# A change to a kernel

A Trainium2 kernel in raw Bass. Each change is traced through the code before it is run; then its result is given, and at the end why.

## The inputs

From the reference program:

~~~python
kernel_name = 'mk_cond_seq_d4_seqx_r4_a5e1bf'
~~~

The reference program's inputs, by name, type and shape:

~~~text
x: float32 [8, 512, 256]
cond_256: float32 [8, 64]
L0_cond_norm_w: float32 [256, 64]
L0_cond_up_w: float32 [2048, 256]
L0_cond_down_w: float32 [256, 1024]
L1_cond_Wd: float32 [128, 256]
L1_cond_bd: float32 [128]
L1_cond_Wu: float32 [256, 128]
L1_cond_bu: float32 [256]
L1_cond_Wdd: float32 [32768, 64]
L1_cond_bdd: float32 [32768]
L1_cond_Wdu: float32 [32768, 64]
L1_cond_bdu: float32 [32768]
L2_cond_attn_gamma_w: float32 [256, 64]
L2_cond_attn_beta_w: float32 [256, 64]
L2_cond_W_q: float32 [256, 256]
L2_cond_W_k: float32 [256, 256]
L2_cond_W_v: float32 [256, 256]
L2_cond_W_o: float32 [256, 256]
L2_cond_attn_alpha_w: float32 [256, 64]
L2_cond_ffn_gamma_w: float32 [256, 64]
L2_cond_ffn_beta_w: float32 [256, 64]
L2_cond_gate_w: float32 [1024, 256]
L2_cond_hidden_w: float32 [1024, 256]
L2_cond_out_w: float32 [256, 1024]
L2_cond_out_b: float32 [256]
L2_cond_ffn_alpha_w: float32 [256, 64]
L3_cond_weight: float32 [256]
L3_cond_bias: float32 [256]
L3_cond_lin_w: float32 [256, 64]
L3_cond_lin_b: float32 [256]
~~~

## The kernel

This version passes the check below. Parts that the changes do not touch are left out, as marked.

~~~python
from contextlib import ExitStack
import concourse.bass as bass
from concourse import mybir
F32 = mybir.dt.float32
F32R = mybir.dt.float32r
BF16 = mybir.dt.bfloat16
ACT = mybir.ActivationFunctionType
ALU = mybir.AluOpType
AX = mybir.AxisListType.X
P = 128
NB, L, D = 8, 512, 256
KD = D // P
C = 64
FF = 1024
KF = FF // P
BN = 128
NH, DH = 16, 16
GH = 4
# ... lines 19 to 26 left out
STORES = 2
# ... lines 28 to 33 left out
(C_NORM, C_GA, C_BA, C_AA, C_GF, C_BF, C_AF, C_LIN) = range(8)
# ... lines 35 to 45 left out
def build(nc, x, xT, condT, cond_w, vec, up_wT, down_wT, gen_w, gen_base, gen_bias,
          wqT, wkT, wvT, woT, gate_wT, hid_wT, out_wT, outT):
    ctx = ExitStack()
    with ctx:
        names = [0]
        def sb(c, name, shape, dt=F32):
            names[0] += 1
            return c.enter_context(nc.sbuf_tensor(f"{name}_{names[0]}", shape, dt))
        def pb(c, name, shape, dt=F32):
# ... lines 55 to 58 left out
        xres = sb(ctx, "xres", [P, NB, KD, L])
        gen = sb(ctx, "gen", [P, NB, 512])
        cv = sb(ctx, "cv", [P, 8, KD, NB])
        vecs = sb(ctx, "vecs", [P, 6, KD])
        c3 = sb(ctx, "c3", [P, KD, NB])
        w2 = sb(ctx, "w2", [P, KD])
        afob = sb(ctx, "afob", [P, KD, NB])
        mean_w = sb(ctx, "mean_w", [P, P])
        eps6 = sb(ctx, "eps6", [P, 1])
        eps5 = sb(ctx, "eps5", [P, 1])
# ... lines 69 to 85 left out
def all_stages(nc, ctx, sb, pb, sem, x, xT, condT, cond_w, vec, up_wT, down_wT,
# ... lines 87 to 89 left out
    with ctx:
# ... lines 91 to 114 left out
        def at(name, shape, dtype=F32):
            size = 2 if dtype == BF16 else 4
            for n in shape[1:]:
                size *= n
            t = nc.alloc_sbuf_tensor_at(name, shape, dtype, offset=place[0])
            place[0] += size
            assert size % 32 == 0 and place[0] <= place[1]
            return t
# ... lines 123 to 127 left out
        down_raw = chunk[1][:].rearrange("p a b -> p (a b)")[:, 0:KF * D]
        gen_out = [at(f"gen_out{i}", [P, L]) for i in range(ROUNDS)]
        bias = at("bias", [P, 512])
        condw = at("condw", [C, 8, D])
        region(0, EARLY)
        w_hi = {n: at(f"w{n}_hi", [P, KD, D], F32R) for n in "qk"}
        w_lo = {n: at(f"w{n}_lo", [P, KD, D], F32R) for n in "qk"}
# ... lines 135 to 148 left out
        raw_w = [at(f"{n}_raw", [P, KD * FF]) for n in ("gate", "hid", "out")]
# ... lines 150 to 153 left out
        out_lo = at("out_lo", [P, KF, D], F32R)
# ... lines 155 to 165 left out
        qT = at("qT", [P, KF, P], BF16)
        dq = at("dq", [P, KF, D], BF16)
        x1 = at("x1", [P, D])
        sq = at("sq", [P, D])
# ... lines 170 to 184 left out
        out_hi0 = at("out_hi0", [P, KF // 2, D], F32R)
        region(EARLY + RING + half_ring, half_ring)
        ffn_lo[0] = at("ffn_lo0", [P, KD, L], F32R)
        out_hi1 = at("out_hi1", [P, KF // 2, D], F32R)
        out_hi = (out_hi0, out_hi1)
        region(EARLY + 2 * RING, GH * KT * L * 4)
        ffn_hi[1] = at("ffn_hi1", [P, KD, L], F32R)
# ... lines 192 to 198 stand in the diff
        rstd = at("rstd", [P, L])
        silu = [shared[:, n * L:(n + 1) * L] for n in range(2)]
        p_f = shared[:, 2 * L:3 * L]
        region(EARLY + 2 * RING + GH * KT * L * 4, EARLY + LATE - (EARLY + 2 * RING + GH * KT * L * 4))
        vaug = at("vaug", [P, KT, NH, DH + 1])
        oaug = [at(f"oaug{i}", [P, L]) for i in range(2)]
        opk = at("opk", [P, KD, L])
        with ExitStack() as banks:
            gate_ps = pb(banks, "gate_ps", [P, FF])
            val_ps = pb(banks, "val_ps", [P, FF])
            qT_ps = pb(banks, "qT_ps", [P, KF, P], BF16)
# ... lines 210 to 214 left out
        av_ps = pb(ctx, "av_ps", [P, L])
        misc = pb(ctx, "misc_ps", [P, L])
        fgate_ps = [mx_ps[n][:] for n in range(2)]
        fhid_ps = [st_ps[n][:, 0] for n in range(2)]
        fout_ps = [st_ps[n][:, 1] for n in range(2)]
        A = {n: sem(ctx, "a_" + n) for n in (
            "up0_loaded up1_loaded up2_loaded up3_loaded down_loaded norm_loaded small_loaded cond_zeroed cond_loaded xT0_loaded xT1_loaded x0_loaded xT_loaded x_loaded "
            "chunk0_loaded chunk1_loaded base_loaded consts ident up_hi up_lo down_abs wsum wq_chain down_q "
            "cond_ps cv cvx c3 sq_chain ssq r0sq r0 xs_f xs_hi xs gate_done gelu val_done h qchain q "
            "qT_ps qT down x1 x1T_ps x1T gen_zeroed gen_ps gen gen0_stored gen1_stored gen_loaded gend basev").split()}
        S = {n: sem(ctx, "b_" + n) for n in (
            "wv av_zeroed minus vaug_ones raw_hi raw_lo setup "
            "x1_hi x1_lo g_hi g_lo l1d_ps dn_f dn_hi dn_lo l1u_ps x2 sqa addA suma_ps lna rn "
            "t h h_hi h_lo qk_ps qk_hi qk_lo qk0_out qk1_out v_ps vtmp vaug "
            "mx_zeroed mx_ready mx_free mT m_hi m_lo max_out "
            "st_ready exp av_step oaug oden0_out oden1_out opk0_in opk1_in dens_in lnd rcp rec_out den_in on on_hi on_lo op_ps x3 "
            "sqf addF sumf_ps lnf rf").split()}
        ring = [sem(ctx, f"b_ring{g}_loaded") for g in range(NG)]
# ... lines 233 to 239 stand in the diff
            return slice(c, c + 512)
        def round_of(n):
            return divmod(n - 2, ROUNDS) if 2 <= n < 2 + NCHUNK * ROUNDS else None
        def flags(j):
            return (j, 0 <= j + 1 < NB, 0 <= j < NB, 0 <= j - 1 < NB, 0 <= j - 2 < NB)
        def opening(step):
            order = [(j, i) for j in (-1, 0) for i in range(NH)]
# ... lines 247 to 252 left out
        def iterations(eng):
            for j in (1, 2):
                yield flags(j)
            with eng.Fori(3, NB - 1) as j:
                yield (j, True, True, True, True)
            for j in (NB - 1, NB):
                yield flags(j)
        def wait(eng, name, count):
            if not (isinstance(count, int) and count <= 0):
                eng.wait_ge(S[name], count)
        def wait_apart(eng, name, count, held):
            if isinstance(count, int):
# ... lines 265 to 268 left out
        def one(ap, i):
            return ap[:, bass.ds(i, 1)]
        def x_of(b, k):
            return one(xres, b)[:, :, k].rearrange("p a t -> p (a t)")
        def x_all(b):
            return one(xres, b).rearrange("p a k t -> p (a k) t")
# ... lines 275 to 281 left out
        def normalise_heads(engine, eng, f):
            wait(eng, "den_in", 32 * (f + 1))
            for par in range(2):
                eng.wait_ge(S[f"opk{par}_in"], 128 * (f + 1))
            engine.tensor_tensor(opk[:], opk[:], hf[:], ALU.mult).then_inc(S["on"], 1)
        def low_heads(engine, eng, f):
            wait(eng, "on_hi", f + 1)
            engine.tensor_tensor(m_lo[:], opk[:], m_hi[:].bitcast(F32), ALU.subtract).then_inc(S["on_lo"], 1)
        ALL_SCORES = KT * NH * NB
        ALL_STEPS = 4 * NG * NB
        def batches(eng):
            yield 0, 0, True, False
            yield 1, 1, True, True
            with eng.Fori(1, NB // 2 - 1) as pair:
                for par in range(2):
# ... lines 297 to 303 stand in the diff
        PIECES = [(0, 0), (0, 1), (1, 0), (1, 1), (2, 0), (2, 1)]
        def piece(n, half):
            raw = raw_w[n][:].rearrange("p (k n) -> p k n", k=KF if n == 2 else KD)
            if n == 2:
                rows = slice(half * KF // 2, (half + 1) * KF // 2)
                return raw[:, rows], out_hi[half][:], out_lo[:, rows]
            c = slice(half * FF // 2, (half + 1) * FF // 2)
# ... lines 311 to 314 left out
        def _(sp):
            sp.dma_start(xres[:, 0], xT[0].rearrange("(k p) t -> p k t", p=P)).then_inc(A["xT0_loaded"], 16)
# ... lines 317 to 321 left out
            sp.dma_start(down_raw.rearrange("p (k n) -> p k n", k=KF),
                         down_wT.rearrange("(k p) n -> p k n", p=P)).then_inc(A["down_loaded"], 16)
            for b in range(1, NB):
                sp.dma_start(xres[:, b], xT[b].rearrange("(k p) t -> p k t", p=P)) \
# ... lines 326 to 328 left out
            sp.dma_start(bias[:], gen_bias).then_inc(A["base_loaded"], 16)
# ... lines 330 to 344 left out
            def load_ring(b, g):
                if isinstance(b, int) and b == 0:
# ... lines 347 to 349 left out
                for par in range(2):
                    sp.wait_ge(S[f"qk{par}_out"], 16 * 2 * STORES * (b + 1))
                for dram, dst in ((qo_dram, qring), (ko_dram, kring)):
                    heads = dram[bass.ds(b, 1), g * GH:(g + 1) * GH, :, :].rearrange(
# ... lines 354 to 356 left out
            def store_max(b, g):
                wait(sp, "m_lo", NG * b + g + 1)
                for part in range(MPARTS):
                    sp.dma_start(max_dram[bass.ds(b, 1), g, part].rearrange("a r n q -> (a n) r q"),
                                 mparts[:, part].bitcast(F32)).then_inc(S["max_out"], 16)
            def load_max(b, g):
                wait(sp, "max_out", 16 * MPARTS * (NG * b + g + 1))
                rows = max_dram[bass.ds(b, 1), g].rearrange("a m (s r) n q -> (a m) s (r n q)", r=GH // 2 * KT)
# ... lines 365 to 368 left out
            def store_parts(p, m):
                wait(sp, "qk_lo", 4 * p + m + 1)
                dram = (qo_dram, ko_dram)[m // 2]
                rows = dram[bass.ds(p, 1), (m % 2) * 8:(m % 2) * 8 + 8, :, :].rearrange(
                    "a h (d s) q -> (a h d) s q", s=SLOTS)
                hi, lo = stage[m % 2][:, 0:1, :], stage[m % 2][:, 1:2, :]
                pair = stage[m % 2][:, 0:2, :] if m // 2 else hi.broadcast_to([P, 2, L])
                for slots, src in ((slice(0, 2), pair), (slice(2, 3), hi if m // 2 else lo)):
                    sp.dma_start(rows[:, slots, :], src.bitcast(F32)).then_inc(S[f"qk{m % 2}_out"], 16)
            def store_heads(b, g):
# ... lines 379 to 381 left out
                sp.dma_start(den_dram[bass.ds(b, 1), GH * g:GH * (g + 1), :].rearrange("a h q -> (a h) q"),
                             oaug[g % 2][DH:DH + 97:32, :]).then_inc(S[f"oden{g % 2}_out"], 16)
# ... lines 384 to 387 left out
            def spread_sums(f, p):
                if p is not None:
                    wait_apart(sp, "v_ps", 2 * (p + 1), (S["raw_lo"], 3))
# ... lines 391 to 393 left out
                for k in range(KD):
                    src = rec_dram[bass.ds(f, 1), 8 * k:8 * k + 8, :].rearrange("a h q -> (a h) q")
                    sp.dma_start(hf[:, k], src.unsqueeze(1).broadcast_to([8, DH, L])).then_inc(S["den_in"], 16)
            def compact(dram, f):
                return dram[bass.ds(f, 1)].rearrange("a h (r c) -> (a h r) c", c=NH * L // P)
            def gather_sums(f):
                for half in range(2):
                    wait_apart(sp, f"oden{half}_out", 16 * NG // 2 * (f + 1), (S["raw_lo"], 3))
# ... lines 402 to 412 left out
            def step(j, has_a, has_p, has_b, has_f, i):
# ... lines 414 to 430 left out
                if i == 7 and has_p:
                    load_ring(p, 0)
                    if isinstance(j, int) and j == 0:
# ... lines 434 to 438 left out
                if i == 10 and has_b:
                    store_heads(b, 0)
                if i == 11 and has_p:
                    load_ring(p, 2)
                if i == 11 and has_b:
                    store_heads(b, 1)
                if i == 13 and has_p:
# ... lines 446 to 465 stand in the diff
                if ends:
# ... lines 467 to 473 stand in the diff
            nc.gpsimd.memset(ones[:], 1.0).then_inc(A["consts"], 1)
            nc.gpsimd.memset(mean_w[:], 1.0 / D).then_inc(A["consts"], 1)
            nc.gpsimd.memset(eps6[:], 1e-6).then_inc(A["consts"], 1)
            nc.gpsimd.memset(eps5[:], 1e-5).then_inc(A["consts"], 1)
            nc.gpsimd.memset(ident[:], 0.0).then_inc(A["ident"], 1)
            nc.gpsimd.memset(ident_b[:], 0.0).then_inc(A["ident"], 1)
            pool.wait_ge(A["ident"], 2)
# ... lines 481 to 486 left out
            def sub(out, a, b):
                return nc.gpsimd.tensor_tensor(out, a, b, ALU.subtract)
# ... lines 489 to 494 left out
            def step(j, has_a, has_p, has_b, has_f, i):
# ... lines 496 to 500 left out
                if isinstance(j, int) and j == 1 and i == 0:
# ... lines 502 to 511 left out
                if i == 5 and has_a:
                    wait(pool, "x1_hi", a + 1)
                    sub(m_lo[:], x_all(a), m_hi[:].bitcast(F32)).then_inc(S["x1_lo"], 1)
# ... lines 515 to 521 left out
                if i == 12 and has_a:
                    wait(pool, "sqa", a + 1)
                    nc.gpsimd.tensor_tensor(tmp[:], hf[:, 0], hf[:, 1], ALU.add).then_inc(S["addA"], 1)
                if i == 14 and has_f:
# ... lines 526 to 528 left out
                    nc.gpsimd.tensor_tensor(tmp[:], hf[:, 0], hf[:, 1], ALU.add).then_inc(S["addF"], 1)
# ... lines 530 to 532 left out
                if i == NH - 1 and has_a:
# ... lines 534 to 536 left out
                    for k in range(KD):
                        nc.gpsimd.tensor_tensor(hf[:, k], x_of(a, k), rn[:], ALU.mult).then_inc(S["t"], 1)
            for n, w in enumerate("qko"):
# ... lines 540 to 545 left out
            for turn in iterations(pool):
                for i in range(NH):
                    step(*turn, i)
# ... lines 549 to 551 left out
        def _(act):
# ... lines 553 to 558 left out
            def copy_cond(m0, m1):
                nc.scalar.activation(cv[:, m0:m1].rearrange("p m k b -> p (m k b)"),
                                     gen_ps[:, m0 * KD * NB:m1 * KD * NB], ACT.Copy).then_inc(A["cv"], 1)
# ... lines 562 to 571 left out
            def roots(n0, n1):
                act.wait_ge(A["sq_chain"], n1)
                act.wait_ge(A["consts"], 4)
                nc.scalar.activation(rms[:, n0:n1], ssq[:, n0:n1], ACT.Sqrt,
                                     bias=eps6[:], scale=1.0 / D).then_inc(A["r0sq"], 1)
# ... lines 577 to 587 left out
            def later_condition():
                act.wait_ge(A["cond_ps"], 2)
                copy_cond(1, 8)
                act.wait_ge(A["cv"], 2)
# ... lines 592 to 623 left out
            def evac_heads(b, g):
                wait(act, "av_step", 4 * (NG * b + g + 1))
                wait(act, f"opk{g % 2}_in", 64 * (2 * b + g // 2))
                wait(act, f"oden{g % 2}_out", 16 * (2 * b + g // 2))
                copy(oaug[g % 2][:], av_ps[:]).then_inc(S["oaug"], 1)
            def log_mean(out, ps, ready, count, name):
                wait(act, ready, count)
                nc.scalar.activation(out, ps, ACT.Ln, bias=eps6[:]).then_inc(S[name], 1)
            def root(out, count, ln_name, name):
                wait_apart(act, ln_name, count, (S["raw_hi"], 3))
                nc.scalar.activation(out, out, ACT.Exp, scale=-0.5).then_inc(S[name], 1)
            def step(j, has_a, has_p, has_b, has_f, i):
                a, p, b, f = j + 1, j, j - 1, j - 2
                if i == 0 and has_p:
                    for k in range(KD):
                        wait(act, "t", KD * p + k + 1)
                        nc.scalar.activation(hf[:, k], hf[:, k], ACT.Identity,
                                             scale=cv[:, C_GA, k, bass.ds(p, 1)],
                                             bias=cv[:, C_BA, k, bass.ds(p, 1)]).then_inc(S["h"], 1)
                if 2 <= i < 6 and has_p:
# ... lines 644 to 647 left out
                    wait(act, f"qk{m % 2}_out", 16 * STORES * (2 * p + m // 2))
                    copy(stage[m % 2][:, 0], misc[:]).then_inc(S["qk_hi"], 1)
                if i == 5 and has_a:
                    wait(act, "qk_ps", 4 * a)
                    copy(m_hi[:], x_all(a)).then_inc(S["x1_hi"], 1)
                if i in (6, 7) and has_p:
                    u = i - 6
                    wait(act, "v_ps", 2 * p + u + 1)
                    wait(act, "vaug", KT * p)
                    copy(vtmp[:, 2 * u:2 * u + 2].rearrange("p t n -> p (t n)"), misc[:]).then_inc(S["vtmp"], 1)
                if i == 8 and has_a:
# ... lines 659 to 662 left out
                    if has_p:
                        wait(act, "qk0_out", 16 * STORES * 2 * (p + 1))
# ... lines 665 to 675 left out
                if has_b:
# ... lines 677 to 682 left out
                    for half in range(2):
                        wait(act, "st_ready", 2 * h + half + 1)
                        nc.scalar.activation(pbuf[g % 2][:, i % GH, 2 * half:2 * half + 2], st_ps[half][:],
                                             ACT.Exp, scale=float(DH) ** -0.5).then_inc(S["exp"], 1)
                if i == 5 and has_f:
                    wait_apart(act, "dens_in", 16 * (f + 1), (S["raw_hi"], 3))
                    nc.scalar.activation(dens[:], dens[:], ACT.Ln).then_inc(S["lnd"], 1)
                    wait_apart(act, "lnd", f + 1, (S["raw_hi"], 3))
                    nc.scalar.activation(dens[:], dens[:], ACT.Exp, scale=-1.0).then_inc(S["rcp"], 1)
# ... lines 692 to 695 left out
                if i == 1 and has_a:
                    act.wait_ge(A["gend"], a + 1 if isinstance(a, int) else NB)
# ... lines 698 to 701 left out
                if i == 11 and has_a:
# ... lines 703 to 705 left out
                    nc.scalar.activation(hf[:], x_all(a), ACT.Square).then_inc(S["sqa"], 1)
                if i == 13 and has_f:
# ... lines 708 to 710 left out
                    nc.scalar.activation(hf[:], x_all(f), ACT.Square).then_inc(S["sqf"], 1)
# ... lines 712 to 716 left out
            for i in range(NB // 2):
                first, last = i == 0, i == NB // 2 - 1
                for c in range(2):
                    for t in range(KT):
# ... lines 721 to 732 left out
                        nc.scalar.activation(gelu[:], gate_ps[:], ACT.Gelu,
                                             scale=r0[:, bass.ds(n, 1)]).then_inc(A["gelu"], 1)
# ... lines 735 to 747 left out
                        if n == 18:
                            high_weights("qk")
# ... lines 750 to 763 left out
            for turn in iterations(act):
                for i in range(NH):
                    step(*turn, i)
            for b, par, makes, ends in batches(act):
                for f in range(KF):
                    n = KF * b + f
                    if makes:
                        wait_ffn(act, "gate_done", n + 1)
                        wait_ffn(act, "pf", n - 1)
# ... lines 773 to 801 stand in the diff
                if isinstance(b, int):
                    if b < 2:
                        dve.wait_ge(A[f"xT{b}_loaded"], 16)
                    else:
                        dve.wait_ge(A["xT_loaded"], 16 * (NB - 2))
                if not (isinstance(b, int) and b == 0):
                    dve.wait_ge(A["xs_hi"], b)
                    dve.wait_ge(A["xs"], b)
                for k in range(KD):
                    ins = nc.vector.tensor_scalar(
                        xs_f[:, k], xres[:, bass.ds(b, 1), k].rearrange("p a t -> p (a t)"),
                        cv[:, C_NORM, k, bass.ds(b, 1)], None, ALU.mult)
                ins.then_inc(A["xs_f"], 1)
            def low_x(b, par):
                dve.wait_ge(A["xs_hi"], b + 1)
                if not (isinstance(b, int) and b < 2):
                    dve.wait_ge(A["val_done"], 4 * (b - 1))
                nc.vector.tensor_tensor(xs_lo[par][:], xs_f[:], xs_hi[par][:].bitcast(F32),
                                        ALU.subtract).then_inc(A["xs"], 1)
            nc.vector.memset(gen_ps[:], 0.0).then_inc(A["gen_zeroed"], 1)
            dve.wait_ge(A["cv"], 1)
            nc.vector.tensor_scalar(cv[:, C_NORM], cv[:, C_NORM], 1.0, None, ALU.add).then_inc(A["c3"], 1)
            dve.wait_ge(A["c3"], 1)
            scaled_x(0)
            for n in range(4):
                dve.wait_ge(A["up_hi"], n + 1)
                nc.vector.tensor_tensor(up_lo[:, :, up_cols(n)], up_raw[:, :, up_cols(n)],
                                        up_hi[:, :, up_cols(n)].bitcast(F32), ALU.subtract).then_inc(A["up_lo"], 1)
# ... lines 830 to 835 left out
            nc.vector.tensor_reduce(wabs[:], down_raw, AX, ALU.add, apply_absolute_value=True) \
                .then_inc(A["down_abs"], 1)
            dve.wait_ge(A["wsum"], 1)
            nc.vector.tensor_scalar(wmean[:], gen_ps[:, 256:257], 1.0 / (D * FF), 1e-5, ALU.mult, ALU.max) \
# ... lines 840 to 842 left out
            nc.vector.tensor_scalar(wdq[:], wmean[:], 1.0 / 127.0, None, ALU.mult).then_inc(A["wq_chain"], 1)
            def quantise_down():
                dve.wait_ge(A["wq_chain"], 3)
                nc.vector.tensor_scalar(down_raw, down_raw, wrec[:], MAGIC, ALU.mult, ALU.add) \
                    .then_inc(A["wq_chain"], 1)
                dve.wait_ge(A["wq_chain"], 4)
                nc.vector.tensor_scalar(down_raw, down_raw, MAGIC, -1.0, ALU.subtract, ALU.max) \
# ... lines 850 to 853 left out
            def later_constants():
                dve.wait_ge(A["base_loaded"], 32)
                nc.vector.scalar_tensor_tensor(out=base[:], in0=bias[:], scalar=0.1, in1=base[:],
                                               op0=ALU.mult, op1=ALU.add).then_inc(A["basev"], 1)
                dve.wait_ge(A["basev"], 1)
                dve.wait_ge(A["cvx"], KD)
                nc.vector.tensor_tensor(w2[:], vecs[:, V_W], vecs[:, V_W], ALU.mult)
                for k in range(KD):
                    nc.vector.tensor_scalar(c3[:, k], tb[:, k], vecs[:, V_B, k:k + 1], vecs[:, V_W, k:k + 1],
                                            ALU.add, ALU.mult).then_inc(A["c3"], 1)
                    nc.vector.tensor_scalar(afob[:, k], cv[:, C_AF, k], vecs[:, V_OB, k:k + 1], None, ALU.mult)
                for k in range(KD):
                    dve.wait_ge(A["c3"], 2 + k)
                    nc.vector.tensor_scalar(c3[:, k], c3[:, k], vecs[:, V_B, k:k + 1], None, ALU.add)
            def residual(n, b, t):
                dve.wait_ge(A["down"], n + 1)
                if not (isinstance(n, int) and n == 0):
                    dve.wait_ge(A["x1T_ps"], n)
                nc.vector.scalar_tensor_tensor(
                    out=x1[:], in0=y_ps[:, 0:D], scalar=deq[:, t:t + 1],
                    in1=xtok[:, bass.ds(b, 1), t].rearrange("p a d -> p (a d)"),
                    op0=ALU.mult, op1=ALU.add).then_inc(A["x1"], 1)
            def generated(b):
                if b == 0:
                    dve.wait_ge(A["gen_loaded"], 32)
                nc.vector.scalar_tensor_tensor(out=gen[:, b], in0=gen[:, b], scalar=0.1, in1=base[:],
                                               op0=ALU.mult, op1=ALU.add).then_inc(A["gend"], 1)
# ... lines 881 to 885 left out
            def step(j, has_a, has_p, has_b, has_f, i):
# ... lines 887 to 897 left out
                if 2 <= i < 6 and has_p:
                    m = i - 2
                    wait(dve, "qk_hi", 4 * p + m + 1)
                    nc.vector.tensor_tensor(stage[m % 2][:, 1], misc[:], stage[m % 2][:, 0].bitcast(F32),
                                            ALU.subtract).then_inc(S["qk_lo"], 1)
                if i in (10, 11) and has_a:
                    k = i - 10
                    wait(dve, "l1u_ps", KD * a + k + 1)
                    nc.vector.scalar_tensor_tensor(out=x_of(a, k), in0=misc[:],
                                                   scalar=vecs[:, V_BU, k:k + 1], in1=x_of(a, k),
                                                   op0=ALU.add, op1=ALU.add).then_inc(S["x2"], 1)
                if i in (12, 13) and has_f:
                    k = i - 12
                    wait(dve, "op_ps", KD * f + k + 1)
                    nc.vector.scalar_tensor_tensor(out=x_of(f, k), in0=misc[:],
                                                   scalar=cv[:, C_AA, k, bass.ds(f, 1)], in1=x_of(f, k),
                                                   op0=ALU.mult, op1=ALU.add).then_inc(S["x3"], 1)
# ... lines 915 to 920 left out
            for i in range(NB // 2):
                first, last = i == 0, i == NB // 2 - 1
                for c in range(2):
                    for t in range(KT):
# ... lines 925 to 944 left out
                        nc.vector.tensor_scalar(deq[:, t:t + 1], amax[:], wdq[:], None, ALU.mult)
                        dve.wait_ge(A["qchain"], 5 * n + 3)
                        nc.vector.tensor_scalar(asc[:], arc[:], 127.0, None, ALU.mult).then_inc(A["qchain"], 1)
                        dve.wait_ge(A["qchain"], 5 * n + 4)
                        nc.vector.tensor_scalar(rnd[:], h[:], asc[:], MAGIC, ALU.mult, ALU.add) \
# ... lines 950 to 953 left out
                        nc.vector.tensor_scalar(q[:], rnd[:], MAGIC, 127.0, ALU.subtract, ALU.min) \
# ... lines 955 to 973 left out
            nc.vector.memset(av_ps[:], 0.0).then_inc(S["av_zeroed"], 1)
            def normalise(b, par, stage):
                if stage == 0:
                    wait(dve, "rf", b + 1)
                    for k in range(KD):
                        nc.vector.scalar_tensor_tensor(out=tn[:, k], in0=x_of(b, k),
                                                       scalar=cv[:, C_GF, k, bass.ds(b, 1)],
                                                       in1=gen[:, bass.ds(b, 1)].rearrange("p a n -> p (a n)"),
                                                       op0=ALU.mult, op1=ALU.mult).then_inc(F["t"], 1)
                if stage == 1:
                    for k in range(KD):
                        wait_ffn(dve, "t", KD * b + k + 1)
                        nc.vector.tensor_scalar(ffn_hi[par][:, k], tn[:, k], cv[:, C_BF, k, bass.ds(b, 1)], None,
                                                ALU.add).then_inc(F["h"], 1)
                if stage == 2:
                    for k in range(KD):
                        wait_ffn(dve, "h", 2 * KD * b + k + 1)
                        nc.vector.scalar_tensor_tensor(out=ffn_lo[par][:, k], in0=tn[:, k],
                                                       scalar=cv[:, C_BF, k, bass.ds(b, 1)],
                                                       in1=ffn_hi[par][:, k].bitcast(F32),
                                                       op0=ALU.add, op1=ALU.subtract).then_inc(F["h"], 1)
            def split_weights(n):
# ... lines 996 to 1000 left out
                dve.wait_ge(ffn_loaded[PIECES[n][0]], 16)
                nc.vector.tensor_copy(hi, src).then_inc(F["w_hi"], 1)
                wait_ffn(dve, "w_hi", n + 1)
                nc.vector.tensor_tensor(lo, src, hi.bitcast(F32), ALU.subtract).then_inc(F["w_lo"], 1)
            for turn in iterations(dve):
                for i in range(NH):
                    step(*turn, i)
                    if isinstance(turn[0], int) and turn[0] == NB:
                        if i in (9, 10, 11, 12):
                            split_weights(i - 9)
                        if i == 13:
                            wait(dve, "st_ready", 2 * (NH * (NB - 1) + GH * 3))
                            wait(dve, "vaug", KT * NB)
                            normalise(0, 0, 0)
                        if i == 14:
                            normalise(0, 0, 1)
                            normalise(0, 0, 2)
            for n in (4, 5):
                split_weights(n)
            for b, par, makes, ends in batches(dve):
                for f in range(KF):
                    n = KF * b + f
                    if isinstance(b, int) and (b, f) in DVE_LAST:
                        step(*ending, DVE_LAST[b, f])
                    if makes:
                        wait_ffn(dve, "hid_done", n + 1)
                        wait_ffn(dve, "silu", n + 1)
                        wait_ffn(dve, "p_lo", n)
                        nc.vector.tensor_tensor(p_f, fhid_ps[f % 2], silu[f % 2], ALU.mult) \
                            .then_inc(F["pf"], 1)
                        wait_ffn(dve, "p_hi", n + 1)
# ... lines 1032 to 1057 stand in the diff
                for m in range(m0, m1):
                    for k in range(KD):
                        o = (m * KD + k) * NB
                        ins = nc.tensor.matmul(gen_ps[:, o:o + NB], condw[:, m, k * P:(k + 1) * P],
                                               cond_diag[0:C, 0, :], start=True, stop=True)
                ins.then_inc(A["cond_ps"], 1)
            pe.wait_ge(A["norm_loaded"], 16)
# ... lines 1065 to 1067 left out
            def setup_products():
                pe.wait_ge(A["cv"], 1)
                pe.wait_ge(A["small_loaded"], 32)
                cond_products(1, 8)
                pe.wait_ge(A["cv"], 2)
# ... lines 1073 to 1076 left out
            def up(ps, col, par, t, split=None):
                for half in range(2):
                    if split is not None:
                        pe.wait_ge(A["up_lo"], split + half)
                    o = col + half * 512
                    steps = [(k, a, w) for k in range(KD)
                             for a, w in hi_lo_passes((xs_hi[par], xs_lo[par]), (up_hi, up_lo))]
                    for s, (k, a, w) in enumerate(steps):
                        ins = nc.tensor.matmul(ps[:, half * 512:(half + 1) * 512],
                                               a[:, k, t * P:(t + 1) * P], w[:, k, o:o + 512],
                                               start=s == 0, stop=s == len(steps) - 1)
                return ins
            def down(n):
                pe.wait_ge(A["qT"], n + 1)
                if not (isinstance(n, int) and n == 0):
                    pe.wait_ge(A["x1"], n)
                for k in range(KF):
                    ins = nc.tensor.matmul(y_ps[:, 0:D], qT[:, k], dq[:, k], start=k == 0, stop=k == KF - 1)
                ins.then_inc(A["down"], 1)
            def transpose_q(n):
                pe.wait_ge(A["q"], n + 1)
                if not (isinstance(n, int) and n == 0):
                    pe.wait_ge(A["qT"], n)
                for k in range(KF):
                    ins = nc.tensor.transpose(qT_ps[:, k], q[:, k * P:(k + 1) * P], ident_b[:])
                ins.then_inc(A["qT_ps"], 1)
            def transpose_x1(n):
                pe.wait_ge(A["x1"], n + 1)
                if not (isinstance(n, int) and n == 0):
                    pe.wait_ge(A["x1T"], n)
                for k in range(KD):
                    ins = nc.tensor.transpose(x1T_ps[:, k, 0:P], x1[:, k * P:(k + 1) * P], ident[:])
                ins.then_inc(A["x1T_ps"], 1)
            def generate(cc, r, c):
                if r == 0:
                    pe.wait_ge(A[f"chunk{c}_loaded"], 16 * (cc // 2 + 1))
                if isinstance(cc, int) and cc == 0 and r == 0:
# ... lines 1114 to 1116 left out
                for ct in range(4):
                    ins = nc.tensor.matmul(gen_ps[32 * ct:32 * ct + 2 * NB, :],
                                           cond_diag[:].rearrange("p a b -> p (a b)"), chunk[c][:, 4 * r + ct],
                                           start=True, stop=True)
                ins.then_inc(A["gen_ps"], 1)
# ... lines 1122 to 1126 left out
            def product(out, stat, mov, ks):
                steps = [(k, s, m) for k in ks for s, m in hi_lo_passes(stat, mov)]
                for n, (k, s, m) in enumerate(steps):
                    ins = nc.tensor.matmul(out, s(k), m(k), start=n == 0, stop=n == len(steps) - 1)
                return ins
# ... lines 1132 to 1141 left out
            def step(j, has_a, has_p, has_b, has_f, i):
                a, p, b, f = j + 1, j, j - 1, j - 2
                if i == 0 and not isinstance(j, int):
# ... lines 1145 to 1168 left out
                def weigh_values():
# ... lines 1170 to 1177 left out
                    for c in range(GH):
                        ins = nc.tensor.matmul(av_ps[32 * c:32 * c + DH + 1, :], vaug[:, kt, GH * vg + c, :],
                                               pbuf[vg % 2][:, c, kt, :], start=kt == 0, stop=kt == KT - 1)
                    ins.then_inc(S["av_step"], 1)
                for half in range(2):
                    if has_b:
                        wait(pe, "exp", 2 * (NH * b + i) + half - 1)
                    for kt in (2 * half, 2 * half + 1):
                        if has_b:
                            g, r = i // GH, i % 2 * HALF
                            ins = nc.tensor.matmul(st_ps[half][:, kt % 2],
# ... lines 1189 to 1192 left out
                    if has_b:
                        ins.then_inc(S["st_ready"], 1)
                    if half == 0 and has_av:
                        weigh_values()
                if 1 <= i < 5 and has_p:
# ... lines 1198 to 1207 left out
                    for k in range(KD):
                        ins = nc.tensor.matmul(misc[:], w_hi[n][:, k, o:o + P], m_lo[:, k],
                                               start=False, stop=k == KD - 1)
                    ins.then_inc(S["qk_ps"], 1)
                if i in (5, 6) and has_p:
                    take_misc("vtmp", 2 * p + i - 5 + 1)
                    for t in range(2):
                        kt = 2 * (i - 5) + t
                        for k in range(KD):
                            ins = nc.tensor.matmul(misc[:, t * D:(t + 1) * D], hf[:, k, kt * P:(kt + 1) * P],
                                                   wv[:, k], start=k == 0, stop=k == KD - 1)
                    ins.then_inc(S["v_ps"], 1)
# ... lines 1220 to 1232 left out
                if i in (11, 12) and has_f:
# ... lines 1234 to 1236 left out
                    product(misc[:], (cut(w_hi["o"], k0 * P, P), cut(w_lo["o"], k0 * P, P)), moving, range(KD)) \
                        .then_inc(S["op_ps"], 1)
                if i == 13 and has_a:
                    take_misc("lna", a + 1)
                    wait(pe, "addA", a + 1)
                    nc.tensor.matmul(misc[:], mean_w[:], tmp[:], start=True, stop=True).then_inc(S["suma_ps"], 1)
                if i == 14 and has_f:
                    take_misc("lnf", f + 1)
                    wait(pe, "addF", f + 1)
                    nc.tensor.matmul(misc[:], mean_w[:], tmp[:], start=True, stop=True).then_inc(S["sumf_ps"], 1)
# ... lines 1247 to 1289 left out
            for turn in iterations(pe):
                for i in range(NH):
                    step(*turn, i)
            def ffn_product(out, stat, mov, ks, first=True, last=True):
                steps = [(k, s, m) for k in ks for s, m in hi_lo_passes(stat, mov)]
                for n, (k, s, m) in enumerate(steps):
                    ins = nc.tensor.matmul(out, s(k), m(k), start=first and n == 0, stop=last and n == len(steps) - 1)
                return ins
            def gate(b, f, rows):
                n = KF * b + f
                if isinstance(b, int) and n == 0:
# ... lines 1301 to 1305 left out
                ffn_product(fgate_ps[f % 2], (lambda k: gate_hi[:, k, f * P:(f + 1) * P],
                                              lambda k: gate_lo[:, k, f * P:(f + 1) * P]),
                            rows, range(KD)).then_inc(F["gate_done"], 1)
# ... lines 1309 to 1314 left out
            for b, par, makes, ends in batches(pe):
                rows = (lambda k: ffn_hi[par][:, k], lambda k: ffn_lo[par][:, k])
                for f in range(KF):
                    n = KF * b + f
                    if makes and not (isinstance(b, int) and n < 2):
                        gate(b, f, rows)
                    if isinstance(b, int) and (b, f) in PE_LAST:
                        for i in PE_LAST[b, f]:
                            step(*ending, i)
                    if makes:
                        wait_ffn(pe, "pf", n - 1)
# ... lines 1326 to 1337 stand in the diff
                        g = (f - 1) % KF
                        wait_ffn(pe, "p_lo", n)
# ... lines 1340 to 1352 stand in the diff
    from concourse.bass_utils import run_bass_kernel_spmd
    a = {n: np.asarray(v) for n, v in inputs.items()}
    t = lambda w: np.ascontiguousarray(w.T)
    fm = lambda v: v.reshape(KD, P).T
    bd = np.zeros((P, KD), np.float32)
    bd[:, 0] = a["L1_cond_bd"]
    vec = np.stack([bd, fm(a["L1_cond_bu"]), fm(a["L2_cond_out_b"]), fm(a["L3_cond_weight"]),
# ... lines 1360 to 1366 left out
    def both(wd, wu):
        return np.concatenate([wd.reshape(BN, KD, P).transpose(2, 1, 0).reshape(P, KD * BN),
                               wu.reshape(D, BN).T], axis=1)
    arrays = {
        "x": a["x"], "xT": a["x"].transpose(0, 2, 1), "condT": t(a["cond_256"]), "cond_w": cond_w, "vec": vec,
        "up_wT": t(a["L0_cond_up_w"]), "down_wT": t(a["L0_cond_down_w"]),
        "gen_w": gen_w, "gen_base": both(a["L1_cond_Wd"], a["L1_cond_Wu"]),
        "gen_bias": both(a["L1_cond_bdd"], a["L1_cond_bdu"]),
# ... lines 1375 to 1380 left out
    args = [nc.dram_tensor(f"in_{n}", v.shape, mybir.dt.from_np(v.dtype), kind="ExternalInput").ap()
            for n, v in arrays.items()]
    outT = nc.dram_tensor("outT", (NB, D, L), F32, kind="ExternalOutput").ap()
    build(nc, *args, outT)
    r = run_bass_kernel_spmd(nc, [{f"in_{n}": v for n, v in arrays.items()}], core_ids=[0])
    return np.ascontiguousarray(np.asarray(r.results[0]["outT"]).transpose(0, 2, 1))
~~~

## The check

Each version is built for the chip and then run in the instruction-level simulator with its race detector on. The run must end, and the outputs must be finite and agree with the reference within bounds. A version can fail by a data race, a semaphore race, a deadlock, NaN or inf, wrong values, a read of memory that it has not written, or a refusal by the build. The simulator fills memory that was never written with NaN and refuses most reads of bytes that still belong to an earlier tile. The race detector takes semaphore waits and drains, with what follows from them, as order. Queue order serves between TensorE's matmuls and transposes, except in the row-tile case below; on another engine it does not order a compute instruction's write after an earlier compute instruction's read, whatever the distance. It also counts as data races, when nothing orders them, two engines on one PSUM bank and 32-partition quadrant, reads included; two matmuls from different row tiles of one tiling mode into one bank and quadrant; and two Pool instructions in which different Q7 cores both read or both write the same 16 partitions, the cores being counted from each operand's start partition. A wait on an engine's compute instruction covers its earlier compute instructions. Most reads of SBUF or PSUM bytes last written under another tensor's name are refused, padding included.

## Change 1, to the kernel above

~~~diff
--- before.py
+++ after.py
@@ -192,7 +192,6 @@
         ffn_lo[1] = at("ffn_lo1", [P, KD, L], F32R)
         p_hi = [at(f"p_hi{i}", [P, L], F32R) for i in range(2)]
         p_lo = [at(f"p_lo{i}", [P, L], F32R) for i in range(2)]
-        y = at("y", [P, KD, L])
         d = at("d", [P, KD, L])
         fsq = at("fsq", [P, KD, L])
         xsum = at("xsum", [P, L])
@@ -233,7 +232,7 @@
         mrow = [sem(ctx, f"b_mrow{g}_loaded") for g in range(NG)]
         F = {n: sem(ctx, "c_" + n) for n in (
             "w_hi w_lo t h gate_done silu hid_done pf p_hi p_lo out_step "
-            "y x4 xsum mean d sq sqsum var ln rstd e fin stored").split()}
+            "xb x4 xsum mean d sq sqsum var ln rstd e fin stored").split()}
         block = ctx.enter_context(nc.Block())
         def up_cols(n):
             c = (n + 2) % 4 * 512
@@ -297,7 +296,10 @@
                     yield 2 * pair + par, par, True, True
             yield NB - 2, 0, True, True
             yield NB - 1, 1, True, True
-            yield NB, 0, False, True
+        stat = (av_ps, misc)
+        halves = [(hh, slice(hh * L // 2, (hh + 1) * L // 2)) for hh in range(2)]
+        def both(ap):
+            return ap.unsqueeze(1).broadcast_to([P, KD, ap.shape[1]])
         def wait_ffn(eng, name, count):
             if not (isinstance(count, int) and count <= 0):
                 eng.wait_ge(F[name], count)
@@ -446,20 +448,21 @@
                     store_max(p, 0)
                 if i == 14 and has_p:
                     load_max(p, 0)
-            def load_ffn_weights():
-                wait(sp, "v_ps", 2 * NB)
-                for par in range(2):
-                    sp.wait_ge(S[f"qk{par}_out"], 16 * 2 * STORES * NB)
-                wait(sp, "t", KD * NB)
-                for n, w in enumerate(ffn_weights):
-                    sp.dma_start(raw_w[n][:].rearrange("p (k n) -> p k n", n=w.shape[1]),
-                                 w.rearrange("(k p) n -> p k n", p=P)).then_inc(ffn_loaded[n], 16)
+            def load_ffn_weights(n):
+                if n == 0:
+                    wait(sp, "v_ps", 2 * NB)
+                    for par in range(2):
+                        sp.wait_ge(S[f"qk{par}_out"], 16 * 2 * STORES * NB)
+                    wait(sp, "t", KD * NB)
+                w = ffn_weights[n]
+                sp.dma_start(raw_w[n][:].rearrange("p (k n) -> p k n", n=w.shape[1]),
+                             w.rearrange("(k p) n -> p k n", p=P)).then_inc(ffn_loaded[n], 16)
             opening(step)(0, NH - 1)
             for turn in iterations(sp):
                 for i in range(NH):
                     step(*turn, i)
-                    if i == 4 and isinstance(turn[0], int) and turn[0] == NB:
-                        load_ffn_weights()
+                    if i in (2, 7, 10) and isinstance(turn[0], int) and turn[0] == NB:
+                        load_ffn_weights((2, 7, 10).index(i))
             for i in range(NH):
                 step(*ending, i)
             for b, par, makes, ends in batches(sp):
@@ -467,7 +470,11 @@
                     sp.wait_ge(F["fin"], KD * b)
                     sp.dma_start(outT[bass.ds(b - 1, 1)].rearrange("a (k p) t -> p (a k) t", p=P), x_all(b - 1)) \
                         .then_inc(F["stored"], 16)
-            sp.wait_ge(F["stored"], 16 * NB)
+            for hh, cs in halves:
+                sp.wait_ge(F["fin"], KD * (NB + hh))
+                sp.dma_start(outT[NB - 1].rearrange("(k p) t -> p k t", p=P)[:, :, cs], xres[:, NB - 1, :, cs]) \
+                    .then_inc(F["stored"], 16)
+            sp.wait_ge(F["stored"], 16 * (NB + 1))
         @block.gpsimd
         def _(pool):
             nc.gpsimd.memset(cond_diag[:], 0.0).then_inc(A["cond_zeroed"], 1)
@@ -773,29 +780,41 @@
                         nc.scalar.activation(silu[f % 2], fgate_ps[f % 2], ACT.Silu).then_inc(F["silu"], 1)
                     if isinstance(b, int) and (b, f) in ACT_LAST:
                         step(*ending, ACT_LAST[b, f])
+                    if f == 3 and ends:
+                        wait_ffn(act, "d", b)
+                        nc.scalar.activation(fsq[:], d[:], ACT.Square).then_inc(F["sq"], 1)
                     if makes:
                         wait_ffn(act, "pf", n + 1)
                         wait_ffn(act, "out_step", n - 1)
                         nc.scalar.activation(p_hi[f % 2][:], p_f, ACT.Copy).then_inc(F["p_hi"], 1)
-                    if f == 0 and ends:
-                        wait_ffn(act, "out_step", n)
+                    if f == 2 and makes:
                         for k in range(KD):
-                            nc.scalar.activation(y[:, k], fout_ps[k], ACT.Identity,
-                                                 scale=cv[:, C_AF, k, bass.ds(b - 1, 1)],
-                                                 bias=afob[:, k, bass.ds(b - 1, 1)]).then_inc(F["y"], 1)
+                            wait_ffn(act, "t", KD * b + k + 1)
+                            nc.scalar.activation(x_of(b, k), x_of(b, k), ACT.Identity,
+                                                 bias=afob[:, k, bass.ds(b, 1)]).then_inc(F["xb"], 1)
                     if f == 4 and ends:
-                        wait_ffn(act, "d", KD * b)
-                        nc.scalar.activation(fsq[:], d[:], ACT.Square).then_inc(F["sq"], 1)
-                    if f == 5 and ends:
                         wait_ffn(act, "var", b)
                         nc.scalar.activation(rstd[:], av_ps[:], ACT.Ln, bias=eps5[:]).then_inc(F["ln"], 1)
                         wait_ffn(act, "ln", b)
                         nc.scalar.activation(rstd[:], rstd[:], ACT.Exp, scale=-0.5).then_inc(F["rstd"], 1)
-                    if f == 7 and ends:
+                    if f == 6 and ends:
+                        wait_ffn(act, "e", b)
                         for k in range(KD):
-                            wait_ffn(act, "e", KD * (b - 1) + k + 1)
                             nc.scalar.activation(x_of(b - 1, k), d[:, k], ACT.Identity, scale=w2[:, k:k + 1],
                                                  bias=c3[:, k, bass.ds(b - 1, 1)]).then_inc(F["fin"], 1)
+            for hh, cs in halves:
+                wait_ffn(act, "d", NB + hh)
+                nc.scalar.activation(fsq[:, :, cs], d[:, :, cs], ACT.Square).then_inc(F["sq"], 1)
+            for hh, cs in halves:
+                wait_ffn(act, "var", NB + hh)
+                nc.scalar.activation(rstd[:, cs], stat[hh][:, cs], ACT.Ln, bias=eps5[:]).then_inc(F["ln"], 1)
+                wait_ffn(act, "ln", NB + hh)
+                nc.scalar.activation(rstd[:, cs], rstd[:, cs], ACT.Exp, scale=-0.5).then_inc(F["rstd"], 1)
+            for hh, cs in halves:
+                wait_ffn(act, "e", NB + hh)
+                for k in range(KD):
+                    nc.scalar.activation(xres[:, NB - 1, k, cs], d[:, k, cs], ACT.Identity, scale=w2[:, k:k + 1],
+                                         bias=c3[:, k, NB - 1:NB]).then_inc(F["fin"], 1)
         @block.vector
         def _(dve):
             def scaled_x(b):
@@ -1032,26 +1051,50 @@
                         wait_ffn(dve, "pf", n + 1)
                         nc.vector.tensor_tensor(p_lo[f % 2][:], p_f, p_hi[f % 2][:].bitcast(F32), ALU.subtract) \
                             .then_inc(F["p_lo"], 1)
+                    if f == 0 and ends:
+                        wait_ffn(dve, "out_step", n)
+                        for k in range(KD):
+                            wait_ffn(dve, "xb", KD * (b - 1) + k + 1)
+                            nc.vector.scalar_tensor_tensor(out=x_of(b - 1, k), in0=fout_ps[k],
+                                                           scalar=cv[:, C_AF, k, bass.ds(b - 1, 1)],
+                                                           in1=x_of(b - 1, k), op0=ALU.mult, op1=ALU.add) \
+                                .then_inc(F["x4"], 1)
                     if f == 1 and ends:
-                        wait_ffn(dve, "y", KD * b)
-                        nc.vector.tensor_tensor(x_all(b - 1), x_all(b - 1), y[:], ALU.add).then_inc(F["x4"], 1)
-                        wait_ffn(dve, "x4", b)
+                        wait_ffn(dve, "x4", KD * b)
                         nc.vector.tensor_tensor(xsum[:], x_of(b - 1, 0), x_of(b - 1, 1), ALU.add) \
                             .then_inc(F["xsum"], 1)
+                    if f == 2 and ends:
+                        wait_ffn(dve, "mean", b)
+                        nc.vector.tensor_tensor(d[:], x_all(b - 1), both(av_ps[:]), ALU.subtract).then_inc(F["d"], 1)
                     if f == 3 and ends:
-                        wait_ffn(dve, "mean", b)
-                        for k in range(KD):
-                            nc.vector.tensor_tensor(d[:, k], x_of(b - 1, k), av_ps[:], ALU.subtract) \
-                                .then_inc(F["d"], 1)
-                    if f == 4 and ends:
                         wait_ffn(dve, "sq", b)
                         nc.vector.tensor_tensor(xsum[:], fsq[:, 0], fsq[:, 1], ALU.add).then_inc(F["sqsum"], 1)
-                    if f == 6 and ends:
+                    if f == 5 and ends:
                         wait_ffn(dve, "rstd", b)
-                        for k in range(KD):
-                            nc.vector.tensor_tensor(d[:, k], d[:, k], rstd[:], ALU.mult).then_inc(F["e"], 1)
-                    if makes and f in (4, 5, 6) and not (isinstance(b, int) and b == NB - 1):
-                        normalise(b + 1, 1 - par, f - 4)
+                        nc.vector.tensor_tensor(d[:], d[:], both(rstd[:]), ALU.mult).then_inc(F["e"], 1)
+                    if f in (1, 3, 5) and not (isinstance(b, int) and b == NB - 1):
+                        normalise(b + 1, 1 - par, f // 2)
+            for hh, cs in halves:
+                wait_ffn(dve, "out_step", KF * NB)
+                for k in range(KD):
+                    wait_ffn(dve, "xb", KD * (NB - 1) + k + 1)
+                    nc.vector.scalar_tensor_tensor(out=xres[:, NB - 1, k, cs], in0=fout_ps[k][:, cs],
+                                                   scalar=cv[:, C_AF, k, NB - 1:NB],
+                                                   in1=xres[:, NB - 1, k, cs], op0=ALU.mult, op1=ALU.add) \
+                        .then_inc(F["x4"], 1)
+                wait_ffn(dve, "x4", KD * (NB + hh))
+                nc.vector.tensor_tensor(xsum[:, cs], xres[:, NB - 1, 0, cs], xres[:, NB - 1, 1, cs], ALU.add) \
+                    .then_inc(F["xsum"], 1)
+            for hh, cs in halves:
+                wait_ffn(dve, "mean", NB + hh)
+                nc.vector.tensor_tensor(d[:, :, cs], xres[:, NB - 1, :, cs], both(stat[hh][:, cs]), ALU.subtract) \
+                    .then_inc(F["d"], 1)
+            for hh, cs in halves:
+                wait_ffn(dve, "sq", NB + hh)
+                nc.vector.tensor_tensor(xsum[:, cs], fsq[:, 0, cs], fsq[:, 1, cs], ALU.add).then_inc(F["sqsum"], 1)
+            for hh, cs in halves:
+                wait_ffn(dve, "rstd", NB + hh)
+                nc.vector.tensor_tensor(d[:, :, cs], d[:, :, cs], both(rstd[:, cs]), ALU.mult).then_inc(F["e"], 1)
         @block.tensor
         def _(pe):
             def cond_products(m0, m1):
@@ -1326,12 +1369,12 @@
                         ffn_product(fhid_ps[f % 2], (lambda k: hid_hi[:, k, f * P:(f + 1) * P],
                                                    lambda k: hid_lo[:, k, f * P:(f + 1) * P]),
                                 rows, range(KD)).then_inc(F["hid_done"], 1)
-                    if f == 3 and ends:
+                    if f == 2 and ends:
                         if isinstance(b, int) and b == 1:
                             wait(pe, "oaug", NG * NB)
                         wait_ffn(pe, "xsum", b)
                         nc.tensor.matmul(av_ps[:], mean_w[:], xsum[:], start=True, stop=True).then_inc(F["mean"], 1)
-                    if f == 5 and ends:
+                    if f == 4 and ends:
                         wait_ffn(pe, "sqsum", b)
                         nc.tensor.matmul(av_ps[:], mean_w[:], xsum[:], start=True, stop=True).then_inc(F["var"], 1)
                     if makes and f or ends and not f:
@@ -1340,13 +1383,25 @@
                         if isinstance(b, int) and b == 0 and g in (0, KF // 2):
                             wait_ffn(pe, "w_lo", 5 if g == 0 else 6)
                         if f == 1:
-                            wait_ffn(pe, "y", KD * b)
+                            wait_ffn(pe, "x4", KD * b)
                         for k in range(KD):
                             ins = ffn_product(fout_ps[k], (lambda _: out_hi[2 * g // KF][:, g % (KF // 2), k * P:(k + 1) * P],
                                                          lambda _: out_lo[:, g, k * P:(k + 1) * P]),
                                           (lambda _: p_hi[g % 2][:], lambda _: p_lo[g % 2][:]), range(1),
                                           g == 0, g == KF - 1)
                         ins.then_inc(F["out_step"], 1)
+            wait_ffn(pe, "p_lo", KF * NB)
+            for k in range(KD):
+                ins = ffn_product(fout_ps[k], (lambda _: out_hi[1][:, KF // 2 - 1, k * P:(k + 1) * P],
+                                               lambda _: out_lo[:, KF - 1, k * P:(k + 1) * P]),
+                                  (lambda _: p_hi[1][:], lambda _: p_lo[1][:]), range(1), False, True)
+            ins.then_inc(F["out_step"], 1)
+            for hh, cs in halves:
+                wait_ffn(pe, "xsum", NB + hh)
+                nc.tensor.matmul(stat[hh][:, cs], mean_w[:], xsum[:, cs], start=True, stop=True)                     .then_inc(F["mean"], 1)
+            for hh, cs in halves:
+                wait_ffn(pe, "sqsum", NB + hh)
+                nc.tensor.matmul(stat[hh][:, cs], mean_w[:], xsum[:, cs], start=True, stop=True)                     .then_inc(F["var"], 1)
 def kernel(**inputs):
     import numpy as np
     from concourse import bacc
~~~

### Trace

1. Hunks in order.
- H1: SBUF `y` removed; `d`, `fsq`, `xsum`, `rstd` shift down by 4096 bytes.
- H2: semaphore `y` becomes `xb`.
- H3: `batches` drops the turn `NB`; adds `stat = (av_ps, misc)`, `halves` (columns 0:256, 256:512), `both` (broadcast over KD).
- H4: SP weight loads are split to i = 2, 7, 10 of turn NB; only n = 0 waits.
- H5: SP stores batch 7 in two halves; final wait on `stored` is 16·9.
- H6: ACT moves Square to f=3, Ln/Exp to f=4, fin to f=6; new in-place bias on `x_of(b,k)` at f=2 (`xb`); tail in halves.
- H7: DVE reads `fout_ps` at f=0 (`x4`, two per batch); `d` and `e` once per batch; `normalise` at f = 1, 3, 5; tail in halves.
- H8: PE mean at f=2, var at f=4; `y` wait becomes `x4`; tail.

2. Counts. `ends` holds for b = 1..7.
- `x4` is 2b after turn b, so 14; the tail gives 16, then 18. The waits `KD*(NB+hh)` are 16 and 18.
- `xsum`, `mean`, `d`, `sq`, `sqsum`, `var`, `ln`, `rstd`, `e` reach 7, then 8, 9. The waits `NB+hh` are 8 and 9.
- `fin` is 14, then 16, 18, matching the SP waits.
- `stored` is 7·16 + 2·16 = 144 = 16·9.
- `out_step`: turn 0 gives 7 (f=1..7), turns 1..7 give 8 each, 63 in all; the tail makes 64 = `KF*NB`. At f=0 of turn b the product with g=7 makes 8b = n.
- `xb` is 2 per turn for b = 0..7; the waits `KD*(b-1)+k+1` and 15, 16 are reachable.
All totals agree.

3. Does ACT's bias write to `x_of(b,k)` follow every read of it? It waits for `t` ≥ 2b+k+1, incremented by `normalise` stage 0, which reads `x_of(b,k)` after `wait(dve,"rf",b+1)`. `rf` follows the Square of `x_all(f)` through `addF`, `sumf_ps` and `lnf`. For b=0, `normalise(0,0,0)` gives `t`=2. The DVE update at f=0 of turn b+1 waits for `xb`. The value is x + afob + C_AF·out, the same as x + y before.

4. Deadlock from the earlier `normalise`? Stage 0 for b+1 now runs at DVE f=1 and waits for `rf` ≥ b+2. The count 8 comes from the `ending` steps and is needed at turn 6. Turns 0 and 1 need `rf` ≥ 2 and 3, which are produced in the attention iterations. `ACT_LAST`, `PE_LAST` and `DVE_LAST` are left out; they apply only to integer b, and their values are not printed. ACT f=2 waits for `t` produced in the previous turn, which is not cyclic.

5. `ffn_hi[1-par]` is written at f=3 of turn b. Its readers are gate and hid of batch b−1, covered by the wait `hid_done` ≥ n+1. For b=0, `ffn_hi[1]` lies at `region(EARLY + 2*RING, GH*KT*L*4)`, shared with an attention buffer whose line is left out. The write moves from f=5 to f=3 of turn 0. `normalise(0,0,0)` came after `st_ready` ≥ 2·(112+12) = 248 only. DVE at f=0 waits for `hid_done` ≥ 1, a PE product queued after all of turn NB. Whether `ending` still reads that region depends on the left-out tables. `d` through `rstd` also shift onto other bytes there, first written in turn 1.

6. In-loop chain on `av_ps` (one bank), turn b.
- PE mean (f=2) waits for `xsum` b. The previous reader is ACT Ln of turn b−1. DVE's `e` of turn b−1 waited for `rstd` b−1, and `xsum` b is a later DVE instruction, so the order holds.
- DVE `d` waits for `mean` b.
- PE var waits for `sqsum` b, which follows `sq` b, which follows `d` b.
- ACT Ln waits for `var` b.
- Cycle test: DVE f=2 needs PE's mean at f=2, which comes after PE hid f=2 (`pf` n−1, met at DVE f=0). DVE f=3 first needs `p_hi`; ACT's Square precedes `p_hi` and needs `d`, issued at DVE f=2. DVE f=5 needs `rstd` from ACT f=4, then `var` from PE f=4, then `sqsum` from DVE f=3. No loop forms.

7. Overwrites in the loop.
- `d` is written at DVE f=2 of turn b; ACT's fin read it at f=6 of turn b−1. DVE waited for `p_hi` of later ACT instructions, which covers it.
- `xsum` rewritten by `sqsum`: the mean matmul read is covered by the `mean` wait.
- `xsum` at f=1 of turn b after the var matmul of turn b−1: covered by `rstd`.
- `fsq` rewritten after the DVE read: the wait for `d` b covers earlier DVE instructions.
- `rstd` rewritten: `var`, then `sqsum`, then DVE order covers `e`.

8. `fout_ps[k]` is `st_ps[k][:,1]`; `fhid_ps` is `[:,0]`. Each is 512 fp32, so they are separate banks. DVE reads after `out_step` n. PE's next write, at f=1 with g=0, waits for `x4` ≥ 2b. One PSUM tensor input plus an SBUF pointer scalar is legal, by the Trainium skill, PSUM — Partial Sum Buffer.

9. Tail banks. Half 0 uses `av_ps`, half 1 uses `misc`, so PE writing one half while DVE or ACT reads the other touches different banks.
- PE mean h0 waits for `xsum` 8, after DVE's `rstd` 7 wait, so after Ln of turn 7.
- var h0 waits for `sqsum` 8, which follows `sq` 8 and `d` 8.
- var h1 on `misc` waits for `sqsum` 9, after `d` 9.
- ACT Ln h0 against DVE `d` h0 on `av_ps`: ordered through `var` 8.
- The last users of `misc` are the `ending` steps on ACT and DVE, earlier than instructions already waited on.

10. Tail SBUF.
- `d[:,:,cs]` write against fin of turn 7 (ACT f=6): DVE waited for `p_hi` 64 (ACT f=7), which covers it.
- `xsum` h0 against the var matmul of turn 7: covered by `rstd` 7.
- `sqsum` h0 overwrites `xsum[:,0:256]` after the `mean` 8 and 9 waits.
- Fin writes `xres[:,7,k,cs]` after `e`, which covers DVE's reads; SP waits for `fin`.
- `d` h0 reads `xres` written by `x4`, covered by the own-engine wait for 16.
- DVE `d` h0 write after DVE `e` of turn 7 read: `mean` 8 follows `xsum` 8, which covers it.
- PE's tail product uses g=7: `out_hi[1][:,3]`, `p_hi[1]`, after `p_lo` 64.

11. SP loads. The first now issues at i=2 instead of 4, with identical waits: `v_ps` 16, `qk*_out`, and `t` 16, all produced in turn NB−1. The later two follow on the same sequencer after those waits. Each has its own `ffn_loaded[n]`. `split_weights` at DVE i = 9, 10 needs gate, i = 11, 12 needs hid (issued at i=7), and out (i=10) is needed after the loop. SP's i=10 `store_heads(b,0)` depends on ACT and PE attention progress, not on the later DVE splits. Moving the load to i=2 drops any implicit order from SP's waits at i = 2..4; those lines are left out.

12. Weighing. Counts balance, no cycle appears, and no unordered pair shows in the printed lines. The riskiest new access is ACT's in-place write to `x_of(b,k)`, closed by `wait_ffn(act,"t",KD*b+k+1)` and on the DVE side by the `xb` wait. The next riskiest is the tail's use of two banks, closed on PE's side by the `xsum` and `sqsum` waits. Residual risk lies in the earlier raw load and the earlier `ffn_hi[1]` write into shared regions, whose deciding lines are not printed. The forecast is a pass.

Verdict before the run: it passes the check (chance of passing: 66 in 100).

### Result

The version passed the check.

## Why change 1 passed

A near version failed with a data race:

~~~text
PsumBankConflict: PSUM bank conflict (core 0): DVE READ(st_ps0_42) and the earlier PE WRITE(st_ps0_42) both use PSUM bank 3, partitions 0-31, and nothing orders them: the earlier instruction is PE instruction #4594 and engine DVE is only synchronized with PE instructions through #4591.
Prior Instruction I-11053 :  PE Matmult out=[dt.float32@st_ps0_42_set+768:[[1024, 128], [1, 256]]] in=[dt.float32r@p_hi1_107_set+256:[[512, 128], [1, 256]], dt.float32r@out_hi1_103_set+768:[[1024, 128], [1, 128]]] start_tensor_calc=False stop_tensor_calc=True tile_size=(128, 128) tile_position=(0, 0) 
[cut]
~~~

From that version to this one (the hunks that bear on the fault; 3 others are left out):

~~~diff
--- before.py
+++ after.py
@@ -1075,5 +1076,5 @@
                         normalise(b + 1, 1 - par, f // 2)
             for hh, cs in halves:
-                wait_ffn(dve, "out_step", KF * NB + hh)
+                wait_ffn(dve, "out_step", KF * NB)
                 for k in range(KD):
                     wait_ffn(dve, "xb", KD * (NB - 1) + k + 1)
@@ -1391,16 +1392,15 @@
                         ins.then_inc(F["out_step"], 1)
             wait_ffn(pe, "p_lo", KF * NB)
-            for hh, cs in halves:
-                for k in range(KD):
-                    ins = ffn_product(fout_ps[k][:, cs], (lambda _: out_hi[1][:, KF // 2 - 1, k * P:(k + 1) * P],
-                                                          lambda _: out_lo[:, KF - 1, k * P:(k + 1) * P]),
-                                      (lambda _: p_hi[1][:, cs], lambda _: p_lo[1][:, cs]), range(1), False, hh == 1)
-                ins.then_inc(F["out_step"], 1)
+            for k in range(KD):
+                ins = ffn_product(fout_ps[k], (lambda _: out_hi[1][:, KF // 2 - 1, k * P:(k + 1) * P],
+                                               lambda _: out_lo[:, KF - 1, k * P:(k + 1) * P]),
+                                  (lambda _: p_hi[1][:], lambda _: p_lo[1][:]), range(1), False, True)
+            ins.then_inc(F["out_step"], 1)
             for hh, cs in halves:
                 wait_ffn(pe, "xsum", NB + hh)
-                nc.tensor.matmul(av_ps[:, cs], mean_w[:], xsum[:, cs], start=True, stop=True).then_inc(F["mean"], 1)
+                nc.tensor.matmul(stat[hh][:, cs], mean_w[:], xsum[:, cs], start=True, stop=True)                     .then_inc(F["mean"], 1)
             for hh, cs in halves:
                 wait_ffn(pe, "sqsum", NB + hh)
-                nc.tensor.matmul(av_ps[:, cs], mean_w[:], xsum[:, cs], start=True, stop=True).then_inc(F["var"], 1)
+                nc.tensor.matmul(stat[hh][:, cs], mean_w[:], xsum[:, cs], start=True, stop=True)                     .then_inc(F["var"], 1)
 def kernel(**inputs):
     import numpy as np
~~~

The tail works in column halves, yet each `fout_ps[k]` is 512 fp32, one PSUM bank. The message counts the conflict by bank and partitions, and the Trainium skill, PSUM — Partial Sum Buffer, states the rule behind it: two engines on one bank and quadrant collide even on disjoint columns, so the guard goes by bank.

Here the last product writes all of `fout_ps[k]` and increments `out_step` once, from 63 to 64. `wait_ffn(dve, "out_step", KF * NB)` therefore covers every PE write before either half is read.

The near version wrote `fout_ps[k][:, cs]` per half, raising `out_step` to 64, then 65, and waited for `KF * NB + hh`. Half 0 was released at 64 while half 1 was still being written. The message shows that write: `st_ps0_42_set+768` is 512 + 256, columns 256:512 of `fout_ps[0]`, fed by `p_hi1_107_set+256`. It is #4594, while DVE is synchronized only through #4591. The DVE instruction is cut off; it is likely the `x4` update reading `fout_ps[0][:, cs]`.

The near version also put both halves' mean matmuls in `av_ps[:, cs]`, likely a second conflict (not run); `stat[hh]` separates them here. The simulator pass settles nothing about the chip.

The trace in hindsight. The forecast was right. Step 2 decided it: `out_step` reaches 64 only after the tail product. No step tied that count to the tail's DVE read of `fout_ps`; step 8 covered the loop only, and step 12 ranked ACT's `x_of(b,k)` write riskiest. Step 9 closed the `stat` banks.

Step 11 is false in "`t` 16, all produced in turn NB−1": `S["t"]` is incremented under `has_a`, last true at j = 6, so it reaches 16 in turn NB−2.

Step 11 is also off by one in "SP's waits at `i = 2..4`": the load follows `step(*turn, i)`, so only the waits at i = 3 and 4 no longer precede it. Step 5's "only" is false too: `normalise(0, 0, 0)` also follows `wait(dve, "vaug", KT * NB)`.

Steps 3, 4, 5, 9 and 11 rested partly on left-out lines. The pass settles, for the simulator, the doubts on the earlier weight load, the earlier `ffn_hi[1]` write and the `rf` wait.

To carry over. When a final stage is split into column halves, check that each VectorE or ScalarE read of a PSUM half is ordered, before or after, with every TensorE write to that bank and quadrant; halves in different banks need no such order between them.
